# A change to a kernel

A Trainium2 kernel in Tile. Each change is traced through the code before it is run; then its result is given, and at the end why.

## The inputs

From the reference program:

~~~python
kernel_name = 'mk_conv_attn_hybrid_d4_conv_nchw128_5daa79'
~~~

The reference program's inputs, by name, type and shape:

~~~text
x: float32 [4, 128, 48, 48]
L0_conv_ln1_g: float32 [128]
L0_conv_ln1_b: float32 [128]
L0_conv_in_proj_w: float32 [512, 128]
L0_conv_conv_w: float32 [256, 1, 3, 3]
L0_conv_conv_b: float32 [256]
L0_conv_x_proj_w: float32 [4, 40, 256]
L0_conv_dt_w: float32 [4, 256, 8]
L0_conv_dt_b: float32 [4, 256]
L0_conv_A_logs: float32 [4, 256, 16]
L0_conv_Ds: float32 [4, 256]
L0_conv_outn_g: float32 [256]
L0_conv_outn_b: float32 [256]
L0_conv_out_proj_w: float32 [128, 256]
L1_conv_w_off: float32 [27, 128, 3, 3]
L1_conv_b_off: float32 [27]
L1_conv_weight: float32 [128, 128, 3, 3]
L1_conv_gamma: float32 [128]
L1_conv_beta: float32 [128]
L1_conv_run_mean: float32 [128]
L1_conv_run_var: float32 [128]
L2_attn_tok_W: float32 [128, 128]
L2_attn_tok_b: float32 [128]
L2_attn_ln1_g: float32 [8, 128]
L2_attn_ln1_b: float32 [8, 128]
L2_attn_Wq: float32 [8, 128, 128]
L2_attn_bq: float32 [8, 128]
L2_attn_Wk: float32 [8, 128, 128]
L2_attn_bk: float32 [8, 128]
L2_attn_Wv: float32 [8, 128, 128]
L2_attn_bv: float32 [8, 128]
L2_attn_Wo: float32 [8, 128, 128]
L2_attn_bo: float32 [8, 128]
L2_attn_ln2_g: float32 [8, 128]
L2_attn_ln2_b: float32 [8, 128]
L2_attn_W1: float32 [8, 128, 512]
L2_attn_b1: float32 [8, 512]
L2_attn_W2: float32 [8, 512, 128]
L2_attn_b2: float32 [8, 128]
L2_attn_proj: float32 [8, 44, 16]
L2_attn_enc_lin_W: float32 [128, 10]
L2_attn_enc_lin_b: float32 [10]
L2_attn_dec_lin_W: float32 [10, 128]
L2_attn_dec_lin_b: float32 [128]
L2_ffn_gate_w: float32 [64, 128]
L2_ffn_gate_b: float32 [64]
L2_ffn_weight1: float32 [64, 129, 512]
L2_ffn_weight2: float32 [64, 513, 128]
L3_attn_qkv_w: float32 [384, 128]
L3_attn_qkv_b: float32 [384]
L3_attn_out_w: float32 [128, 128]
L3_attn_out_b: float32 [128]
L3_ffn_gate_w: float32 [64, 128]
L3_ffn_gate_b: float32 [64]
L3_ffn_weight1: float32 [64, 129, 512]
L3_ffn_weight2: float32 [64, 513, 128]
~~~

## The kernel

This version passes the check below. Parts that the changes do not touch are left out, as marked.

~~~python
from contextlib import ExitStack
import numpy as np
import concourse.bass as bass
import concourse.tile as tile
from concourse import mybir
from concourse.masks import make_identity
F32 = mybir.dt.float32
I32 = mybir.dt.int32
AF = mybir.ActivationFunctionType
ALU = mybir.AluOpType
AX = mybir.AxisListType
PSUM = bass.MemoryType.PSUM
DRAM = bass.MemoryType.DRAM
P = 128
NB = 4
C = 128
HW = 48
L = HW * HW
NT = L // P
BLK = 384
NBLK = L // BLK
G3 = BLK // P
DI = 256
ND = DI // P
NS = 16
NR = 8
NK = 4
CH = 768
# ... lines 29 to 39 left out
FCH = -(-NH2 * NF // P)
VW = DH2 + 1
# ... lines 42 to 45 left out
TOPK = 8
# ... lines 47 to 49 left out
DH3 = C // NH3
NP3 = NH3 // 2
# ... lines 52 to 55 left out
class Env:
    def __init__(self, ctx, tc):
        self.tc, self.nc = tc, tc.nc
        nc = self.nc
        self.const = ctx.enter_context(tc.tile_pool(name="const", bufs=1))
        self.ident = self.const.tile([P, P], F32, name="ident")
# ... lines 62 to 75 left out
CT = 512
HBUF = 3
HB = BLK // 2
def _layer0(ctx, env, dr, io, table, offs):
    nc, tc, ident = env.nc, env.tc, env.ident
    cp = ctx.enter_context(tc.tile_pool(name="l0c", bufs=1))
    wp = ctx.enter_context(tc.tile_pool(name="l0w", bufs=1))
    sp = ctx.enter_context(tc.tile_pool(name="l0s", bufs=2))
# ... lines 84 to 86 left out
    py = ctx.enter_context(tc.tile_pool(name="l0y", bufs=1, space=PSUM))
# ... lines 88 to 113 left out
    one = cp.tile([P, 1], F32, name="one")
# ... lines 115 to 118 left out
    nc.vector.reduce_sum(dsum, Ds, axis=AX.X)
# ... lines 120 to 264 left out
    def prepare(x, before_it):
        k, at = x.k, x.at
# ... lines 267 to 281 left out
        def projected(s):
            nc.scalar.copy(t["xd"][:, bass.ts(s, BLK)], t.pop("pp"))
            if s == CH // BLK - 1:
                x.rows = dr.tile([NS, CH], F32, name="rows", bufs=2)
# ... lines 286 to 303 left out
        def parts(s, d):
# ... lines 305 to 330 left out
        def total(d, which):
# ... lines 332 to 375 left out
    def spread(x, n):
# ... lines 377 to 396 left out
    def times_b(x, n, engine):
        if engine is nc.gpsimd:
            h = sp.tile([P, ND, CH], F32, name="h", bufs=HBUF)
            x.__dict__.setdefault("h", {})[n] = h
            own = slice(x.ct, x.ct + CT)
            nc.gpsimd.tensor_mul(h[:, 1, own], x.du[:, 1, own], x.rB[n][:, own])
        elif engine is nc.vector:
            own = slice(x.cv, x.cv + CH - CT)
            b = x.rB.pop(n)[:, own].unsqueeze(1).to_broadcast([P, ND, CH - CT])
            nc.vector.tensor_mul(x.h[n][:, :, own], x.du[:, :, own], b)
# ... lines 407 to 416 left out
    def scan(x, n, d, part=None):
        h, da = x.h[n][:, d, :], x.dA[n, d]
        b, first = h, 0.0
        if x.before is not None:
            first = x.before.carry[:, d, n : n + 1]
        if part == 0:
            own = slice(x.ct, x.ct + CT)
            h, da, b = h[:, own], da[:, own], b0
        elif part == 1:
            own = slice(x.cv, x.cv + CH - CT)
            i = CT - 1 if x.k < 2 else CH - CT
            first = h[:, i : i + 1]
            h, da = h[:, own], da[:, own]
# ... lines 430 to 435 left out
    def keep(x, n):
        if x.ci < NCH - 1:
            end = CH - 1 if x.k < 2 else 0
            nc.gpsimd.tensor_copy(x.carry[:, :, n : n + 1], x.h[n][:, :, end : end + 1])
    def turn(x, n, q):
        tt = ps.tile([P, 2, DI], F32, name="ps", tag="ps")
        for m in range(2):
            for d in range(ND):
                nc.tensor.transpose(
                    tt[:, m, bass.ts(d, P)], x.h[n][:, d, bass.ts(2 * q + m, P)], ident
# ... lines 446 to 452 left out
    def back(x, n, q):
        for m in range(2):
            hs = x.hs.pop((n, q, m))
            for d in range(ND):
                nc.tensor.matmul(
                    yp[:, q, (2 * d + m) * P : (2 * d + m + 1) * P],
                    hs[:, bass.ts(d, P)],
                    ident,
# ... lines 461 to 466 left out
    def take(x, q):
        if q == 0:
            x.ys = sp.tile([P, ND, CH], F32, name="ys", bufs=1)
        nc.scalar.copy(
            x.ys[:, :, q * 2 * P : (q + 1) * 2 * P],
            yp[:, q, :].rearrange("p (d f) -> p d f", d=ND),
        )
    def collect(x, d):
# ... lines 475 to 480 left out
        else:
            dst = y[:, d, x.at : x.at + CH]
        if x.k == 0:
            nc.vector.scalar_tensor_tensor(
                dst,
                u_hw[:, d, x.at : x.at + CH],
# ... lines 487 to 495 left out
    def after(im, j):
# ... lines 497 to 510 left out
        def turn_y(g0, g1):
            t["pt"] = pt = psum(P, g1 - g0, DI)
            for g in range(g0, g1):
                for d in range(ND):
                    nc.tensor.transpose(
                        pt[:, g - g0, bass.ts(d, P)], t["yb"][:, d, bass.ts(g, P)], ident
                    )
        def turned(g0, g1):
            if g0 == 0:
                t["yt"] = sp.tile([P, G3, DI], F32, name="yt", bufs=1)
            nc.scalar.copy(t["yt"][:, g0:g1, :], t.pop("pt"))
            if g1 == G3:
                t["first"], t["second"] = standardise(t["yt"])
        def back_y(d):
            t["pt"] = pt = psum(P, BLK)
            for g in range(G3):
                nc.tensor.transpose(pt[:, bass.ts(g, P)], t["yt"][:, g, bass.ts(d, P)], ident)
        def normed(d):
# ... lines 529 to 534 left out
            nc.scalar.activation(
                t["yn"][:, d, :],
                t.pop("pt"),
# ... lines 538 to 550 left out
        def gate_out(d):
            if d == 0:
                t["z"] = sp.tile([P, ND, BLK], F32, name="yb" if banks else "yt", bufs=1)
            nc.scalar.copy(t["z"][:, d, :], t.pop("pz"))
# ... lines 555 to 565 left out
        def added():
            nc.vector.tensor_add(t["xb"], t["xb"], t.pop("po"))
            nc.gpsimd.tensor_copy(rows_of(pads[0], j), by_row(t["xb"]))
        def to_table():
            t["pt"] = pt = psum(P, G3, P)
            for g in range(G3):
                nc.tensor.transpose(pt[:, g, :], t["xb"][:, bass.ts(g, P)], ident)
        def out():
            xt = sp.tile([P, G3, C], F32, name="xt")
            nc.scalar.copy(xt, t.pop("pt"))
            nc.sync.dma_start(im.tok[cols, :].rearrange("(g p) c -> p g c", p=P), xt)
            if j == NBLK - 1:
# ... lines 578 to 606 left out
    def offsets(im, j):
        t = {}
        def own(*shape):
            return pu.tile(list(shape), F32, name="pu", tag="pu") if banks else psum(*shape)
        def third(i, n):
            if n == 0:
                t["pp"] = own(NOFF, HB)
            taps(t["pp"], woT, pads[0], 2 * j + i, 3 * n, 3 * n + 3)
        def rows(i):
# ... lines 616 to 622 left out
            nc.scalar.activation(
                t["fo"][:, bass.ts(i, HB)], t.pop("pp"), AF.Identity, bias=bo
            )
        def turn():
            t["pt"] = pt = own(P, G3, NOFF)
            for g in range(G3):
                nc.tensor.transpose(
                    pt[:, g, :], t["fo"][:, bass.ts(g, P)], ident[:NOFF, :NOFF]
                )
        def out():
            ft = sp.tile([P, G3, NOFF], F32, name="ft")
            nc.vector.tensor_copy(ft, t.pop("pt"))
            i0 = im.b * NT + j * G3
            nc.sync.dma_start(offs[:, i0 : i0 + G3, :], ft)
        return [
# ... lines 638 to 640 left out
            lambda: (rows(0), third(1, 0)),
            lambda: third(1, 1),
            lambda: third(1, 2),
            lambda: rows(1),
# ... lines 645 to 647 left out
    def post(im):
        if banks:
            lists = [f(im, j) for f in (after, offsets) for j in range(NBLK)]
            starts = [6 * j for j in range(NBLK)]
            starts += [9 * j + 23 for j in range(NBLK)]
            return merged(lists, starts)
        return merged([after(im, j) for j in range(NBLK)], 18) + chained(
            [offsets(im, j) for j in range(NBLK)]
        )
    images = [Image(b) for b in range(NB)]
    pieces = [Piece(images[b], *p) for b in range(NB) for p in PIECES]
# ... lines 659 to 663 left out
    class Lane:
        def __init__(self, items, places):
            self.items, self.places, self.at, self.done = items, places, 0, 0
        def go(self):
            self.at += 1
            while self.done * self.places < len(self.items) * min(self.at, self.places):
                self.items[self.done]()
                self.done += 1
    with tc.manual_schedule(engines=ORDERED):
        free = [(pf, "pf"), (ps, "ps"), (ps, "ps")]
        banks += free
        for s in pre(images[0]):
# ... lines 676 to 681 left out
        for g in range(2):
            do(spread, g)
# ... lines 684 to 692 left out
        for g in range(len(pieces) * NS + 2):
# ... lines 694 to 697 left out
            if (p, n) == (0, 5) and b < NB:
                if b:
                    items = post(images[b - 1])
# ... lines 701 to 707 left out
            if (p, n) == (5, 0) and b + 1 < NB:
                lanes["image"] = Lane(pre(images[b + 1]), 3 * 6 * NS)
# ... lines 710 to 715 left out
            do(spread, g + 2)
# ... lines 717 to 721 left out
            if ended:
                take(ended, 2)
            do(turn, g - 1, 2)
            do(back, g - 1, 0)
            if ending:
                take(ending, 0)
            fill()
            do(back, g - 1, 1)
            if ending:
                take(ending, 1)
# ... lines 732 to 742 left out
        for s in post(images[-1]):
            s()
def layer1(env, io, table, offs, T):
    with ExitStack() as ctx:
        _layer1(ctx, env, io, table, offs, T)
def _layer1(ctx, env, io, table, offs, T):
    nc, tc, ident = env.nc, env.tc, env.ident
    cp = ctx.enter_context(tc.tile_pool(name="l1c", bufs=1))
    sp = ctx.enter_context(tc.tile_pool(name="l1s", bufs=2))
    ps = ctx.enter_context(tc.tile_pool(name="l1p", bufs=3, space=PSUM))
    po = ctx.enter_context(tc.tile_pool(name="l1o", bufs=2, space=PSUM))
# ... lines 754 to 757 left out
    def row(name):
        t = cp.tile([P, C], F32, name=name)
        nc.scalar.dma_start(t, io[name].to_broadcast([P, C]))
# ... lines 761 to 770 left out
    for b in range(NB):
# ... lines 772 to 804 left out
        for i in range(NT):
            sT = sp.tile([P, TAPS, P], F32, name="sT")
            for t0 in range(0, TAPS, 3):
                pt = ps.tile([P, 3, P], F32, name="pt")
                for t in range(t0, t0 + 3):
                    g = sp.tile([P, 4 * C], F32, name="g", bufs=8)
                    j = i * TAPS + t
                    nc.gpsimd.indirect_dma_start(
# ... lines 813 to 815 left out
                        in_offset=bass.IndirectOffsetOnAxis(ap=idx[:, j : j + 1], axis=0),
                    )
                    gw = sp.tile([P, 4, C], F32, name="gw", bufs=4)
                    nc.vector.tensor_mul(
                        gw,
                        g.rearrange("p (q c) -> p q c", c=C),
                        wq[:, i, t, :].unsqueeze(2).to_broadcast([P, 4, C]),
                    )
                    for q in range(4):
                        nc.tensor.matmul(
                            pt[:, t - t0, :], gw[:, q, :], ident, start=q == 0, stop=q == 3
# ... lines 827 to 832 left out
            nc.scalar.activation(T[:, b * NT + i, :], out, AF.Relu)
def normed_T(env, sp, ps, src, mean, rstd, i0, out, scale=1.0, bias=None):
# ... lines 835 to 847 left out
    for g in range(G3):
        nc.tensor.transpose(pt[:, bass.ts(g, P)], xn[:, g, :], env.ident)
    if bias is None:
# ... lines 851 to 853 left out
def layer2(env, io, T):
    with ExitStack() as ctx:
        _layer2(ctx, env, io, T)
NBL = NB * NBLK
# ... lines 858 to 862 left out
def _layer2(ctx, env, io, T):
    nc, tc, ident, ones = env.nc, env.tc, env.ident, env.ones_row
    cp = ctx.enter_context(tc.tile_pool(name="l2c", bufs=1))
    wp = ctx.enter_context(tc.tile_pool(name="l2w", bufs=2))
    bp = ctx.enter_context(tc.tile_pool(name="l2b", bufs=3))
    sp = ctx.enter_context(tc.tile_pool(name="l2s", bufs=2))
    dr = ctx.enter_context(tc.tile_pool(name="l2d", bufs=1, space=DRAM))
    ps = ctx.enter_context(tc.tile_pool(name="l2p", bufs=7, space=PSUM))
    pcp = ctx.enter_context(tc.tile_pool(name="l2pc", bufs=1, space=PSUM))
# ... lines 872 to 878 left out
    cos = load("l2_cos", [P, L])
    sin = load("l2_sin", [P, L])
    sq_sum = load("l2_sqsum", [P, NH2])
    own = load("l2_own", [P, FCH, NH2, VW])
# ... lines 883 to 887 left out
    nc.sync.dma_start(dec_b[:, 0, :], io["l2_dec_b"].to_broadcast([P, C]))
    tok_w = load("l2_tok_w", [P, C])
    tok_b = cp.tile([P, 1, C], F32, name="tok_b")
    nc.sync.dma_start(tok_b[:, 0, :], io["l2_tok_b"].to_broadcast([P, C]))
# ... lines 892 to 898 left out
    h = T
    kept = dr.tile([P, NB * NT, C], F32, name="kept")
    def chunk(c):
        return slice(c * P, min((c + 1) * P, NF * NH2))
    def at(b, j):
        return slice(b * NT + j * G3, b * NT + (j + 1) * G3)
# ... lines 905 to 933 left out
    def transposed(xn, pt):
        for g in range(G3):
            nc.tensor.transpose(pt[:, bass.ts(g, P)], xn[:, g, :], ident)
    pe = bp.tile([P, NT, C], F32, name="dk")
    nc.scalar.dma_start(pe, io["l2_pe"])
    nc.gpsimd.tensor_add(pe, pe, tok_b.to_broadcast([P, NT, C]))
    st1 = []
    for b in range(NB):
        first = stats()
        for j in range(NBLK):
            nc.sync.dma_start(kept[:, at(b, j), :], h[:, at(b, j), :])
# ... lines 945 to 947 left out
        for j in range(NBLK):
# ... lines 949 to 955 left out
            nc.vector.tensor_add(h[:, at(b, j), :], pp, pe[:, j * G3 : (j + 1) * G3, :])
            measure(st1[b], b, j)
        finish(st1[b], 0, NT)
    def weights(i):
# ... lines 960 to 967 left out
        w["rows"] = weight("rows", [1, 2, C])
        w["col"] = lambda c: cols[:, i, c : c + 1]
        return w
    def prepare(w):
# ... lines 972 to 977 left out
        rows = w["rows"]
        pb = psum(1, C)
        nc.tensor.matmul(pb, w["col"](BV), w["wo"], start=True, stop=True)
        nc.vector.tensor_add(rows[:, 0, :], rows[:, 0, :], pb)
        pb = psum(P, 2, C)
        nc.tensor.matmul(pb, ones, rows.rearrange("p r c -> p (r c)"), start=True, stop=True)
        w["bias"] = wp.tile([P, 2, C], F32, name="bias")
        nc.scalar.copy(w["bias"], pb)
    def biased(w, r, b, j):
        hb = h[:, at(b, j), :]
        nc.gpsimd.tensor_add(hb, hb, w["bias"][:, r : r + 1, :].to_broadcast([P, G3, C]))
    def rotated(w, name, b0, b1, xT, j):
        a = bass.ts(j, BLK)
        pa, pb = psum(P, BLK), psum(P, BLK)
        nc.tensor.matmul(pa, w[name], xT, start=True, stop=True)
        nc.tensor.matmul(pb, w[name + "r"], xT, start=True, stop=True)
# ... lines 994 to 996 left out
        nc.vector.scalar_tensor_tensor(q, pa, b0, cos[:, a], op0=ALU.add, op1=ALU.mult)
        nc.scalar.activation(sq, pa, AF.Square, bias=b0)
        nc.vector.scalar_tensor_tensor(r, pb, b1, sin[:, a], op0=ALU.add, op1=ALU.mult)
        nc.gpsimd.tensor_add(q, q, r)
        return q, sq
    class Layer:
        def __init__(self, i, first):
# ... lines 1004 to 1006 left out
            self.second = [stats() for b in range(NB)]
            self.after = [stats() for b in range(NB)]
            self.image = [{} for b in range(NB)]
            self.block = {}
    def block(y, n):
        b, j = divmod(n, NBLK)
# ... lines 1013 to 1017 left out
    def k1(y, n):
        t, s, b, j = block(y, n)
        col = y.w["col"]
        if j % (NBLK // 2) == 0:
            s.setdefault("dk", []).append(bp.tile([P, NT // 2, NH2 * NF], F32, name="dk"))
            s.setdefault("v", []).append(bp.tile([P, NT // 2, NH2, VW], F32, name="v"))
        if j == 0:
            s["kmax"] = sp.tile([P, NT, NH2], F32, name="kmax")
            s["xs"] = sp.tile([P, NBLK], F32, name="xs")
# ... lines 1027 to 1041 left out
    def k3(y, n):
        t, s, b, j = block(y, n)
        t0 = j * G3 % (NT // 2)
        dk, v = s["dk"][2 * j // NBLK], s["v"][2 * j // NBLK]
# ... lines 1046 to 1054 left out
        for g in range(G3):
# ... lines 1056 to 1059 left out
            nc.vector.reduce_max(
                s["kmax"][:, i, :], pd.rearrange("p (h m) -> p h m", m=NF), axis=AX.X
            )
        for g in range(G3):
            nc.vector.tensor_mul(
                vt[:, g, :, :DH2],
                pv[:, g, :C].rearrange("p (h d) -> p h d", d=DH2),
                vt[:, g, :, DH2:].to_broadcast([P, NH2, DH2]),
            )
    def largest_keys(s):
        km = sp.tile([P, NH2], F32, name="km")
        top = sp.tile([NH2, 1], F32, name="top")
        wide = sp.tile([NH2, NH2], F32, name="wide")
        s["kall"] = sp.tile([P, NH2], F32, name="kall")
        def tokens():
            nc.vector.reduce_max(km, s["kmax"].rearrange("p t h -> p h t"), axis=AX.X)
            xs = sp.tile([P, 1], F32, name="xs1")
            nc.vector.reduce_sum(xs, s["xs"], axis=AX.X)
# ... lines 1078 to 1081 left out
        def partitions():
            pt = psum(NH2, P)
            nc.tensor.transpose(pt, km, ident)
            nc.vector.reduce_max(top, pt, axis=AX.X)
            nc.vector.tensor_scalar(
                wide, ident[:NH2, :NH2], top, -1.0, op0=ALU.mult, op1=ALU.mult
            )
        def spread():
            pt = psum(P, NH2)
            nc.tensor.matmul(pt, ones8, wide, start=True, stop=True)
# ... lines 1092 to 1094 left out
        return [wait, wait, partitions, spread]
# ... lines 1096 to 1099 left out
    def context(y, s, c):
# ... lines 1101 to 1114 left out
        nc.vector.tensor_mul(s["kv"][:n, c, :], out, own[:n, c].rearrange("p h d -> p (h d)"))
    def q0(y, n):
        t, s, b, j = block(y, n)
        col = y.w["col"]
        t["q"], t["qsq"] = rotated(y.w, "wq", col(BQ), col(BQS), t.pop("xT"), j)
    def q1(y, n):
        t, s, b, j = block(y, n)
        for g in range(G3):
# ... lines 1123 to 1127 left out
            mx = sp.tile([P, NH2], F32, name="mx", bufs=4)
            nc.vector.reduce_max(mx, dd, axis=AX.X)
            nc.vector.tensor_add(mx, mx, pd[:, NH2 * NF :])
            e = e_bufs[g][:, : NH2 * NF]
            nc.vector.tensor_sub(
                e.rearrange("p (h m) -> p h m", m=NF),
                dd,
                mx.unsqueeze(2).to_broadcast([P, NH2, NF]),
            )
            nc.scalar.activation(e, e, AF.Exp)
    def q2(y, n):
        t, s, b, j = block(y, n)
        t["eT"] = []
        for g in range(G3):
            pt = psum(P, FCH, P)
            for c in range(FCH):
                nc.tensor.transpose(pt[:, c, :], e_bufs[g][:, bass.ts(c, P)], ident)
# ... lines 1145 to 1147 left out
    def q3(y, n):
# ... lines 1149 to 1164 left out
        nc.vector.tensor_mul(
            t["o"].rearrange("p g (h d) -> p (g h) d", d=DH2),
            pnv[:, :, :DH2],
            rd.to_broadcast([P, G3 * NH2, DH2]),
# ... lines 1169 to 1175 left out
    def q5(y, n):
# ... lines 1177 to 1182 left out
        nc.vector.tensor_add(h[:, at(b, j), :], h[:, at(b, j), :], pp)
# ... lines 1184 to 1205 left out
    def f3(y, n):
# ... lines 1207 to 1217 left out
        nc.vector.tensor_add(h[:, at(b, j), :], h[:, at(b, j), :], pp)
# ... lines 1219 to 1224 left out
    def m0(y, n):
# ... lines 1226 to 1229 left out
        transposed(h[:, at(b, j), :], pt)
# ... lines 1231 to 1240 left out
    def m2(y, n):
# ... lines 1242 to 1247 left out
        nc.vector.tensor_add(h[:, at(b, j), :], pp, dec_b.to_broadcast([P, G3, C]))
# ... lines 1249 to 1261 left out
    def whole(y, n):
        if n % NBLK == NBLK - 1:
            s = y.image[n // NBLK]
# ... lines 1265 to 1267 left out
    def some(count):
        for _ in range(count):
            if pieces:
                pieces.pop(0)()
# ... lines 1272 to 1304 left out
    for b in range(NB):
        for j in range(NBLK):
            t = sp.tile([P, G3, C], F32, name="r")
            nc.sync.dma_start(t, kept[:, at(b, j), :])
            th = sp.tile([P, G3, C], F32, name="eT", bufs=G3)
            nc.scalar.activation(th, h[:, at(b, j), :], AF.Tanh)
            nc.vector.tensor_add(T[:, at(b, j), :], t, th)
def experts(env, io, pre, T, out=None):
    with ExitStack() as ctx:
        _experts(ctx, env, io, pre, T, out)
def _experts(ctx, env, io, pre, T, final):
    nc, tc, ident = env.nc, env.tc, env.ident
    cp = ctx.enter_context(tc.tile_pool(name=pre + "c", bufs=1))
    wp = ctx.enter_context(tc.tile_pool(name=pre + "w", bufs=4))
    sp = ctx.enter_context(tc.tile_pool(name=pre + "s", bufs=2))
    ps = ctx.enter_context(tc.tile_pool(name=pre + "p", bufs=8, space=PSUM))
    w1_io, w2_io = io[pre + "w1"], io[pre + "w2"]
    npair = NB // 2
# ... lines 1323 to 1333 left out
    xh = cp.tile([P, NB * NT, C], F32, name="xh")
    G = cp.tile([P, npair, L], F32, name="G")
    pooled = cp.tile([P, NE, QC], F32, name="pooled")
    nc.gpsimd.memset(pooled, 0.0)
    oT = cp.tile([P, NB, NE], F32, name="oT")
    image = [{} for b in range(NB)]
    def measure(b):
        t = image[b]
        def tiles(i0):
            if i0 == 0:
                t["st"] = sp.tile([P, NT, nc.vector.BN_STATS_DIM], F32, name="st")
                t["mv"] = sp.tile([P, NT, nc.vector.BN_AGGR_DIM], F32, name="mv", bufs=NB)
                t["rstd"] = sp.tile([P, NT], F32, name="rstd", bufs=NB)
                t["shift"] = sp.tile([P, NT], F32, name="shift", bufs=NB)
            for i in range(i0, i0 + G3):
                nc.vector.bn_stats(out=t["st"][:, i, :], in_=T[:, b * NT + i, :])
# ... lines 1350 to 1358 left out
    def gates(q):
        t = {}
        def norm(j):
            for r in range(2):
                b = 2 * q + r
                m = image[b]
                for g in range(G3):
                    i = j * G3 + g
                    src, dst = T[:, b * NT + i, :], xh[:, b * NT + i, :]
# ... lines 1368 to 1380 left out
        def turn(j):
            t[j] = []
            for r in range(2):
                pt = psum(P, BLK)
                for g in range(G3):
                    i = (2 * q + r) * NT + j * G3 + g
                    nc.tensor.transpose(pt[:, bass.ts(g, P)], xh[:, i, :], ident)
# ... lines 1388 to 1393 left out
        def project(j):
            pg = psum(P, BLK)
            for r, xT in enumerate(t.pop(j)):
# ... lines 1397 to 1400 left out
        def step(j):
            if j + 1 < NBLK:
                norm(j + 1)
            if 0 <= j < NBLK:
# ... lines 1405 to 1407 left out
        return [lambda j=j: step(j) for j in range(-1, NBLK + 1)]
    def select(q):
        p = G[:, q, :]
        t = {}
        def largest():
            t["top"] = sp.tile([P, TOPK], F32, name="top")
            nc.vector.max(out=t["top"], in_=p)
            t["mx"] = sp.tile([P, 1], F32, name="mx")
            nc.vector.tensor_scalar_mul(t["mx"], t["top"][:, :1], -1.0)
        def exps():
            t["total"] = sp.tile([P, 1], F32, name="total")
            nc.scalar.activation(t["top"], t["top"], AF.Exp, bias=t["mx"])
            nc.scalar.activation(p, p, AF.Exp, bias=t["mx"], accum_out=t["total"])
        def rest():
            nc.vector.reciprocal(t["total"], t["total"])
            t["rest"] = sp.tile([P, L], F32, name="rest", bufs=1)
            nc.vector.match_replace(
                out=t["rest"], in_to_replace=t["top"], in_values=p, imm_value=0.0
            )
            t["GT"] = sp.tile([P, NT, P], F32, name="GT", bufs=1)
        def keep(j):
            a = bass.ts(j // 2, 2 * BLK)
            if j % 2 == 0:
                nc.vector.tensor_sub(p[:, a], p[:, a], t["rest"][:, a])
                nc.vector.tensor_scalar_mul(p[:, a], p[:, a], t["total"])
            pt = psum(P, G3, P)
            for g in range(G3):
                nc.tensor.transpose(pt[:, g, :], p[:, bass.ts(j * G3 + g, P)], ident)
# ... lines 1436 to 1448 left out
        return (
            [largest, exps, rest]
            + [lambda j=j: keep(j) for j in range(NBLK)]
            + [lambda r=r: pool(r) for r in range(2)]
        )
    class Group:
# ... lines 1455 to 1462 left out
        def own(self, g):
            e = self.e0 + g
            return ident[:NE, e : e + 1].to_broadcast([NE, QC])
        def hidden(self):
# ... lines 1467 to 1475 left out
            for g in range(EG):
                nc.tensor.matmul(
                    ph[g * QC : (g + 1) * QC, :], self.own(g), b1, start=False, stop=True
# ... lines 1479 to 1481 left out
        def turned(self):
            pt = psum(P, NHC, P)
            for c in range(NHC):
                nc.tensor.transpose(pt[:, c, :], self.h[:, :, c], ident)
            self.hT = sp.tile([P, NHC, P], F32, name="hT")
            nc.vector.tensor_copy(self.hT, pt)
        def output(self):
# ... lines 1489 to 1498 left out
            for g in range(EG):
                nc.tensor.matmul(
                    po[g * QC : (g + 1) * QC, :], self.own(g), b2, start=False, stop=True
# ... lines 1502 to 1504 left out
        def keep(self):
            pt = psum(P, EG, QC)
            nc.tensor.transpose(pt.rearrange("p g t -> p (g t)"), self.o4, ident)
            nc.vector.tensor_copy(
                oT[:, :, self.e0 : self.e0 + EG].rearrange("p b e -> p e b"), pt[:, :, :NB]
            )
    def turn_T(tT, n):
        pt = psum(P, BLK)
        for g in range(G3):
            nc.tensor.transpose(pt[:, bass.ts(g, P)], T[:, n * G3 + g, :], ident)
# ... lines 1515 to 1525 left out
    with tc.manual_schedule(engines=ORDERED):
# ... lines 1527 to 1531 left out
        if final is not None:
            tT = cp.tile([P, NB * L], F32, name="tT", tag="xh")
        last, turns = None, 0
        for n in range(NE // EG + 1):
# ... lines 1536 to 1544 left out
            while tT is not None and turns * (NE // EG) < NB * NBLK * n:
# ... lines 1546 to 1548 left out
        for q in range(npair):
            pt = psum(P, C)
            both_oT = oT[:, 2 * q : 2 * q + 2, :].rearrange("p b e -> p (b e)")
            nc.tensor.transpose(pt, both_oT, ident)
            o = sp.tile([P, C], F32, name="o")
            nc.scalar.copy(o, pt)
            halves = [slice(r * NE, (r + 1) * NE) for r in range(2)]
            for j in range(NBLK):
                pp = [psum(P, BLK) for r in range(2)]
                if final is None:
# ... lines 1559 to 1565 left out
                                stop=True,
                            )
                    for r in range(2):
                        i0 = (2 * q + r) * NT + j * G3
                        dst = T[:, i0 : i0 + G3, :].rearrange("p g c -> p (g c)")
                        nc.vector.tensor_add(dst, dst, pp[r])
                    continue
                for r, half in enumerate(halves):
                    nc.tensor.matmul(
                        pp[r], o[half, :], G[half, q, bass.ts(j, BLK)], start=True, stop=True
                    )
                for r in range(2):
                    b = 2 * q + r
                    res = sp.tile([P, BLK], F32, name="res", tag=f"xT{r}")
                    nc.vector.tensor_add(res, tT[:, bass.ts(b * NBLK + j, BLK)], pp[r])
                    nc.sync.dma_start(final[b][:, bass.ts(j, BLK)], res)
# ... lines 1582 to 1587 stand in the diff
    cp = ctx.enter_context(tc.tile_pool(name="l3c", bufs=1))
    bp = ctx.enter_context(tc.tile_pool(name="l3b", bufs=2))
# ... lines 1590 to 1596 stand in the diff
        nc.sync.dma_start(t, io[name])
        return t
    def psum(*shape):
        return ps.tile(list(shape), F32, name="ps", tag="ps")
    w_qk = load("l3_wqk", [P, 2, NP3, P])
    b_qk = load("l3_bqk", [P, 2, NP3])
    w_v = load("l3_wv", [P, C])
    v_b = load("l3_v_b", [P, 1])
    oT_w = load("l3_owT", [P, C])
    o_b = load("l3_ob", [1, C])
    bias = cp.tile([P, 1, C], F32, name="bias")
    later = load("l3_later", [P, P])
    spread = [cp.tile([P, G3, P], F32, name=f"spread{i}") for i in range(NP3)]
    values = [cp.tile([P, NT, NH3, 2 * DH3], F32, name=f"v{i}") for i in range(2)]
    class Image:
        def __init__(self, b):
            self.b = b
            self.T = T[:, b * NT : (b + 1) * NT, :]
            self.v = values[b % 2]
    def normed(im):
        t = {}
        def some(g0):
            if g0 == 0:
# ... lines 1620 to 1622 left out
                im.q = bp.tile([P, NP3, L], F32, name="q")
                im.k = bp.tile([P, NP3, L], F32, name="k")
            for g in range(g0, g0 + G3):
                nc.vector.bn_stats(out=t["st"][:, g, :], in_=im.T[:, g, :])
# ... lines 1627 to 1631 left out
    def prepare(im, j):
        at = bass.ts(j, BLK)
        t = {}
        def norm():
            t["xn"] = sp.tile([P, G3, C], F32, name="xn")
            for g in range(G3):
                i = j * G3 + g
                nc.vector.tensor_scalar(
                    t["xn"][:, g, :],
                    im.T[:, i, :],
# ... lines 1642 to 1646 left out
        def turn():
            own = im.T[:, j * G3 : (j + 1) * G3, :]
            nc.gpsimd.tensor_add(own, own, bias.to_broadcast([P, G3, C]))
            pt = psum(P, BLK)
            for g in range(G3):
                nc.tensor.transpose(pt[:, bass.ts(g, P)], t["xn"][:, g, :], ident)
            t["xT"] = sp.tile([P, BLK], F32, name="xT")
            nc.scalar.copy(t["xT"], pt)
        def project(s, p):
            pq = psum(P, BLK)
            nc.tensor.matmul(pq, w_qk[:, s, p, :], t["xT"], start=True, stop=True)
            if s:
                nc.scalar.activation(
                    im.k[:, p, at], pq, AF.Identity, bias=b_qk[:, s, p : p + 1]
                )
            else:
                nc.vector.tensor_scalar(
                    im.q[:, p, at],
                    pq,
                    b_qk[:, s, p : p + 1],
                    DH3**-0.5,
                    op0=ALU.add,
                    op1=ALU.mult,
                )
        def value():
            pv = psum(P, G3, C)
            for g in range(G3):
                nc.tensor.matmul(
                    pv[:, g, :], t["xT"][:, bass.ts(g, P)], w_v, start=True, stop=True
                )
            nc.scalar.copy(
                im.v[:, j * G3 : (j + 1) * G3, :, :DH3],
                pv.rearrange("p g (h d) -> p g h d", d=DH3),
            )
# ... lines 1681 to 1724 stand in the diff
            for g in range(G3):
                nc.tensor.matmul(pp[:, g, :], oT[:, bass.ts(g, P)], oT_w, start=True, stop=True)
            dst = im.T[:, j * G3 : (j + 1) * G3, :]
            nc.vector.tensor_add(dst, dst, pp)
        return project
    class Block:
        def __init__(self, im, j, p):
            self.im, self.j, self.p = im, j, p
            self.last = (j + 1) * G3 - 1
    def scores(x, t):
        g0 = max(t - x.j * G3, 0)
        cols = slice(g0 * P, BLK)
        sc = pb.tile([P, 2, 512], F32, name="scT")
        for r in range(2):
            rows = slice(r * 64, r * 64 + 64)
            nc.tensor.matmul(
                sc[:, r, cols],
                x.im.k[rows, x.p, bass.ts(t, P)],
                x.im.q[rows, x.p, x.j * BLK + g0 * P : (x.j + 1) * BLK],
# ... lines 1744 to 1747 left out
        nc.scalar.activation(pT[:, :, cols], sc[:, :, cols], AF.Exp)
        if t >= x.j * G3:
            own = pT[:, :, g0 * P : (g0 + 1) * P]
            nc.gpsimd.affine_select(
                out=own,
                in_=own,
# ... lines 1754 to 1760 left out
    def weighed(x, t):
        g0 = max(t - x.j * G3, 0)
        cols = slice(g0 * P, BLK)
        if t == 0:
            x.out = po.tile([P, BLK], F32, name="out")
        pT = x.pT.pop(t)
# ... lines 1767 to 1774 left out
        if t == x.last:
# ... lines 1776 to 1779 left out
            for r in range(2):
                for i in range(2):
                    ch, at = (2 * x.p + r) * DH3, r * 64 + i * DH3
                    nc.sync.dma_start(
                        x.im.sums[i][ch : ch + DH3, :], raw[at : at + DH3, :]
# ... lines 1785 to 1801 left out
    for s in spread:
        nc.gpsimd.memset(s, 0.0)
    for v in values:
        nc.gpsimd.memset(v, 1.0)
    images = [Image(b) for b in range(NB)]
    blocks = [Block(im, j, p) for im in images for j in range(NBLK) for p in range(NP3)]
    def preparation(im):
        return normed(im) + [s for j in range(NBLK) for s in prepare(im, j)]
    def run(steps):
        for s in steps:
            s()
    with tc.manual_schedule(engines=ORDERED):
        pr = psum(1, C)
        nc.tensor.matmul(pr, v_b, oT_w, start=True, stop=True)
        nc.vector.tensor_add(o_b, o_b, pr)
        pr = psum(P, C)
# ... lines 1818 to 1824 stand in the diff
        for i, x in enumerate(blocks):
# ... lines 1826 to 1842 stand in the diff
                if others and (t % 2 == 0 or n < 7):
                    others.pop(0)()
                waiting.append((x, t))
                if len(waiting) > UNIT_LAG:
                    y, s = waiting.pop(0)
# ... lines 1848 to 1859 stand in the diff
                doing += divide(y)
        run(doing)
def program(tc, io, out):
    with ExitStack() as ctx:
        env = Env(ctx, tc)
        nc = tc.nc
        with ExitStack() as conv:
            dr = conv.enter_context(tc.tile_pool(name="dr", bufs=1, space=DRAM))
            table = dr.tile([NB * TROWS, 4 * C], F32, name="table")
            offs = dr.tile([P, NB * NT, NOFF], F32, name="offs")
            layer0(env, dr, io, table, offs)
            state = ctx.enter_context(tc.tile_pool(name="state", bufs=1))
            T = state.tile([P, NB * NT, C], F32, name="T")
            layer1(env, io, table, offs, T)
        layer2(env, io, T)
        experts(env, io, "f2_", T)
        layer3(env, io, T)
        experts(env, io, "f3_", T, out)
def positions(dim):
# ... lines 1879 to 1881 left out
    s = np.arange(L, dtype=np.float32)[:, None] * inv[None, :].astype(np.float32)
    return np.sin(s), np.cos(s)
def constants():
    n, c = np.arange(L), np.arange(C)
# ... lines 1886 to 1891 left out
    own = np.zeros((FCH * P, NH2, VW), np.float32)
    for h in range(NH2):
        own[h * NF : (h + 1) * NF, h] = 1.0
    eps = np.zeros((NH2, VW), np.float32)
    eps[:, DH2] = L * EPSF
    return {
        "l1_grid": grid.reshape(2, NT, P, TAPS).transpose(2, 0, 1, 3),
        "l2_sin": np.tile(np.repeat(sin, 2, axis=1), (1, NH2)).T * sign[:, None],
        "l2_cos": np.tile(np.repeat(cos, 2, axis=1), (1, NH2)).T,
        "l2_pe": np.concatenate(positions(C), axis=1).reshape(NT, P, C).transpose(1, 0, 2),
# ... lines 1902 to 1904 left out
        "l2_own": own.reshape(FCH, P, NH2, VW).transpose(1, 0, 2, 3),
        "l2_eps": eps.reshape(1, NH2 * VW),
        "l3_later": np.where(c[:, None] < c, np.float32(NEG), np.float32(0.0)),
    }
def layout(i):
    def chunks(a):
        a = a.reshape(a.shape[:-1] + (ND, P))
        return a.transpose((a.ndim - 1, a.ndim - 2) + tuple(range(a.ndim - 2)))
    def swapped(a):
        return a.reshape(a.shape[:-1] + (C // 2, 2))[..., ::-1].reshape(a.shape)
    l0 = {k[8:]: v for k, v in i.items() if k.startswith("L0_conv_")}
    l1 = {k[8:]: v for k, v in i.items() if k.startswith("L1_conv_")}
    l2 = {k[8:]: v for k, v in i.items() if k.startswith("L2_attn_")}
    l3 = {k[8:]: v for k, v in i.items() if k.startswith("L3_attn_")}
    perm = [*range(0, 2 * TAPS, 2), *range(1, 2 * TAPS, 2), *range(2 * TAPS, NOFF)]
    cols = [l2["ln1_g"], l2["ln1_b"], l2["bq"], swapped(l2["bq"]), l2["bk"], swapped(l2["bk"])]
    cols += [l2["bv"], l2["ln2_g"], l2["ln2_b"]]
    cols += [l2["b1"][:, f : f + P] for f in range(0, DFF, P)]
    proj = np.zeros((NL, C, NH2 * NF), np.float32)
# ... lines 1924 to 1934 stand in the diff
        "l0_ln_g": l0["ln1_g"][:, None],
        "l0_ln_b": l0["ln1_b"][:, None],
        "l0_ipT": l0["in_proj_w"].T,
        "l0_cw": l0["conv_w"].reshape(ND, P, TAPS).transpose(1, 0, 2),
        "l0_cb": chunks(l0["conv_b"]),
        "l0_xpT": chunks(l0["x_proj_w"]),
        "l0_dtT": l0["dt_w"].transpose(2, 0, 1),
        "l0_dtb": chunks(l0["dt_b"]),
        "l0_Al": l0["A_logs"].reshape(NK, ND, P, NS).transpose(2, 1, 0, 3),
        "l0_Ds": chunks(l0["Ds"]),
        "l0_og": chunks(l0["outn_g"]),
        "l0_ob": chunks(l0["outn_b"]),
        "l0_opT": l0["out_proj_w"].T.reshape(ND, P, C).transpose(1, 0, 2),
        "l1_woT": l1["w_off"].reshape(NOFF, C, TAPS)[perm].transpose(1, 2, 0),
        "l1_bo": l1["b_off"][perm][:, None],
        "l1_w": l1["weight"].reshape(C, C, TAPS).transpose(1, 2, 0),
# ... lines 1951 to 1964 left out
        "l2_w2": l2["W2"].reshape(NL, DFF // P, P, C).transpose(0, 2, 1, 3),
        "l3_wqk": w_qk,
        "l3_bqk": b_qk,
        "l3_wv": l3["qkv_w"][2 * C :].T,
        "l3_v_b": l3["qkv_b"][2 * C :, None],
        "l3_owT": l3["out_w"].T,
        "l3_ob": l3["out_b"][None],
# ... lines 1972 to 1976 left out
    for pre, name in (("f2_", "L2_ffn_"), ("f3_", "L3_ffn_")):
        o[pre + "gate_w"] = i[name + "gate_w"].T
# ... lines 1979 to 1982 left out
def kernel(**inputs):
# ... lines 1984 to 1992 left out
    out = nc.dram_tensor("out", (NB, C, L), F32, kind="ExternalOutput").ap()
# ... lines 1994 to 1996 left out
    return r.results[0]["out"].reshape(NB, C, HW, HW)
~~~

## The check

Each version is built for the chip and then run in the instruction-level simulator with its race detector on. The run must end, and the outputs must be finite and agree with the reference within bounds. A version can fail by a data race, a semaphore race, a deadlock, NaN or inf, wrong values, a read of memory that it has not written, or a refusal by the build. The simulator fills memory that was never written with NaN and refuses most reads of bytes that still belong to an earlier tile. Tile gives a tile its slot at its first write; tiles of one tag take their slots in the order in which the code first writes them, while other ready work may be reordered; a deadlock over slots is found when the kernel is built. The race detector takes semaphore waits and drains, with what follows from them, as order. Queue order serves between TensorE's matmuls and transposes, except in the row-tile case below; on another engine it does not order a compute instruction's write after an earlier compute instruction's read, whatever the distance. It also counts as data races, when nothing orders them, two engines on one PSUM bank and 32-partition quadrant, reads included; two matmuls from different row tiles of one tiling mode into one bank and quadrant; and two Pool instructions in which different Q7 cores both read or both write the same 16 partitions, the cores being counted from each operand's start partition. A wait on an engine's compute instruction covers its earlier compute instructions. Most reads of SBUF or PSUM bytes last written under another tensor's name are refused, padding included.

## Change 1, to the kernel above

~~~diff
--- before.py
+++ after.py
@@ -1582,6 +1582,7 @@
 def layer3(env, io, T):
     with ExitStack() as ctx:
         _layer3(ctx, env, io, T)
+KW = 512
 UNIT_LAG = 3
 def _layer3(ctx, env, io, T):
     nc, tc, ident = env.nc, env.tc, env.ident
@@ -1590,7 +1591,7 @@
     sp = ctx.enter_context(tc.tile_pool(name="l3s", bufs=2))
     ps = ctx.enter_context(tc.tile_pool(name="l3p", bufs=1, space=PSUM))
     pa = ctx.enter_context(tc.tile_pool(name="l3a", bufs=1, space=PSUM))
-    pb = ctx.enter_context(tc.tile_pool(name="l3x", bufs=2, space=PSUM))
+    pb = ctx.enter_context(tc.tile_pool(name="l3x", bufs=1, space=PSUM))
     po = ctx.enter_context(tc.tile_pool(name="l3o", bufs=1, space=PSUM))
     def load(name, shape):
         t = cp.tile(shape, F32, name=name)
@@ -1681,44 +1682,48 @@
         return [norm, turn] + [
             lambda s=s, p=p: project(s, p) for s in range(2) for p in range(NP3)
         ] + [value]
-    def largest(im, j, p):
-        neg = spread[p]
+    def largest(im, j):
         t = {}
         def part(i, s):
             n = (i + 1) * P
-            at, end = s * 512, min(s * 512 + 512, n)
+            at, end = s * KW, min(s * KW + KW, n)
             if s == 0:
-                t["mx"] = sp.tile([P, 2, 5], F32, name="mx")
-            sc = pa.tile([P, 2, 512], F32, name="sc")
-            for r in range(2):
-                rows = slice(r * 64, r * 64 + 64)
-                nc.tensor.matmul(
-                    sc[:, r, : end - at],
-                    im.q[rows, p, bass.ts(i, P)],
-                    im.k[rows, p, at:end],
-                    start=True,
-                    stop=True,
-                )
+                t["mx"] = sp.tile([P, 2, NP3, -(-L // KW)], F32, name="mx")
+            sc = pa.tile([P, 2, NP3, KW], F32, name="sc")
+            for p in range(NP3):
+                for r in range(2):
+                    r0 = r * 64 + p * DH3
+                    rows = slice(r0, r0 + DH3)
+                    nc.tensor.matmul(
+                        sc[:, r, p, : end - at],
+                        im.q[rows, p, bass.ts(i, P)],
+                        im.k[rows, p, at:end],
+                        start=True,
+                        stop=True,
+                    )
             if end == n:
-                own = sc[:, :, n - P - at : n - at]
-                nc.vector.tensor_add(own, own, later.unsqueeze(1).to_broadcast([P, 2, P]))
-            nc.vector.reduce_max(t["mx"][:, :, s], sc[:, :, : end - at], axis=AX.X)
+                own = sc[:, :, :, n - P - at : n - at]
+                mask = later.unsqueeze(1).unsqueeze(1).to_broadcast([P, 2, NP3, P])
+                nc.vector.tensor_add(own, own, mask)
+            nc.vector.reduce_max(t["mx"][:, :, :, s], sc[:, :, :, : end - at], axis=AX.X)
             if end == n:
-                top = sp.tile([P, 2], F32, name="top")
-                nc.vector.reduce_max(top, t["mx"][:, :, : s + 1], axis=AX.X)
-                nc.vector.tensor_scalar_mul(neg[:, i - j * G3, DH3 :: 2 * DH3], top, -1.0)
-        def take():
+                top = sp.tile([P, 2, NP3], F32, name="top")
+                nc.vector.reduce_max(top, t["mx"][:, :, :, : s + 1], axis=AX.X)
+                for p in range(NP3):
+                    neg = spread[p][:, i - j * G3, (1 - p) * DH3 :: 2 * DH3]
+                    nc.vector.tensor_scalar_mul(neg, top[:, :, p], -1.0)
+        def take(p):
             pm = psum(P, BLK)
             for g in range(G3):
-                nc.tensor.transpose(pm[:, bass.ts(g, P)], neg[:, g, :], ident)
+                nc.tensor.transpose(pm[:, bass.ts(g, P)], spread[p][:, g, :], ident)
             at = bass.ts(j, BLK)
             nc.vector.tensor_add(im.q[:, p, at], im.q[:, p, at], pm)
         parts = [
             lambda i=i, s=s: part(i, s)
             for i in range(j * G3, (j + 1) * G3)
-            for s in range(-(-(i + 1) * P // 512))
+            for s in range(-(-(i + 1) * P // KW))
         ]
-        return parts, take
+        return parts, lambda: [take(p) for p in range(NP3)]
     def output(im, j, oT):
         def project():
             pp = psum(P, G3, C)
@@ -1818,7 +1823,7 @@
         nc.tensor.matmul(pr, env.ones_row, o_b, start=True, stop=True)
         nc.scalar.copy(bias[:, 0, :], pr)
         run(normed(images[0]) + prepare(images[0], 0))
-        parts, take = largest(images[0], 0, 0)
+        parts, take = largest(images[0], 0)
         run(parts + [take])
         others = [s for j in range(1, NBLK) for s in prepare(images[0], j)]
         waiting, done, doing = [], [], []
@@ -1826,17 +1831,19 @@
             n = x.last + 1
             if x.j == 0 and x.p == 0 and x.im.b + 1 < NB:
                 others += preparation(images[x.im.b + 1])
-            following = blocks[i + 1] if i + 1 < len(blocks) else None
-            parts, take = largest(following.im, following.j, following.p) if following else ([], None)
-            if following and following.im is x.im and x.im.b == 0:
-                need = (NBLK - 1 - following.j) * (2 + 2 * NP3 + 1)
-                need += 0 if x.im.b + 1 == NB else len(preparation(images[1]))
-                while len(others) > need:
-                    others.pop(0)()
-            total = len(parts)
+            following = blocks[i + NP3] if i + NP3 < len(blocks) else None
+            if x.p == 0:
+                parts, take = largest(following.im, following.j) if following else ([], None)
+                total, units = len(parts), 0
+                if following and following.im is x.im and x.im.b == 0:
+                    need = (NBLK - 1 - following.j) * (2 + 2 * NP3 + 1)
+                    need += 0 if x.im.b + 1 == NB else len(preparation(images[1]))
+                    while len(others) > need:
+                        others.pop(0)()
             for t in range(n):
                 scores(x, t)
-                while parts and (total - len(parts)) * max(n - 1, 1) < total * (t + 1):
+                units += 1
+                while parts and (total - len(parts)) * (NP3 * n - 1) < total * units:
                     parts.pop(0)()
                 if doing:
                     doing.pop(0)()
@@ -1848,12 +1855,13 @@
                     weighed(y, s)
                     if s == y.last and y.p == NP3 - 1:
                         doing += divide(y)
-            run(parts)
-            if following and following.im is not x.im:
-                run(others)
-                others = []
-            if take:
-                take()
+            if x.p == NP3 - 1:
+                run(parts)
+                if following and following.im is not x.im:
+                    run(others)
+                    others = []
+                if take:
+                    take()
         for y, s in waiting:
             weighed(y, s)
             if s == y.last and y.p == NP3 - 1:
@@ -1924,11 +1932,14 @@
     for h in range(NH2):
         proj[:, h * DH2 : (h + 1) * DH2, h * NF : (h + 1) * NF] = l2["proj"].transpose(0, 2, 1)
     w_qk = np.zeros((C, 2, NP3, 2, 2, DH3), np.float32)
-    w_qk[:, :, :, :, 0] = l3["qkv_w"][: 2 * C].T.reshape(C, 2, NP3, 2, DH3)
+    wide = l3["qkv_w"][: 2 * C].T.reshape(C, 2, NP3, 2, DH3)
+    for p in range(NP3):
+        w_qk[:, :, p, :, p] = wide[:, :, p]
     w_qk = w_qk.reshape(C, 2, NP3, P)
     b_qk = np.zeros((2, NP3, 2, 2, DH3), np.float32)
-    b_qk[:, :, :, 0] = l3["qkv_b"][: 2 * C].reshape(2, NP3, 2, DH3)
-    b_qk[1, :, :, 1, 0] = 1.0
+    for p in range(NP3):
+        b_qk[:, p, :, p] = l3["qkv_b"][: 2 * C].reshape(2, NP3, 2, DH3)[:, p]
+        b_qk[1, p, :, 1 - p, 0] = 1.0
     b_qk = b_qk.reshape(2, NP3, P).transpose(2, 0, 1)
     o = {
         "x": i["x"].reshape(NB, C, L),
~~~

### Trace

1. The hunks, in order.
- `KW = 512`: a name for the key chunk width.
- Pool `l3x` (`pb`, tag `scT`, `[P, 2, 512]` fp32) goes from `bufs=2` to `bufs=1`.
- `largest` loses `p`. `mx` becomes `[P, 2, NP3, 5]`, `sc` in `pa` becomes `[P, 2, NP3, KW]`, the matmuls read 32-row slices at `r0`, `top` is `[P, 2, NP3]`, the `spread[p]` column moves, and `take` loops over `p`.
- The first call becomes `largest(images[0], 0)`.
- Main loop: `following = blocks[i + NP3]`, parts are built only at `x.p == 0`, and pacing goes by `units`.
- The tail (`run(parts)`, `run(others)`, `take()`) runs only at `x.p == NP3 - 1`.
- Host layout: head data of pair `p` moves to half `p` of each 64-row group, the ones row to half `1 - p`.

2. Constants. `NH3` is left out. The reshape `w_qk` of `(C, 2, NP3, 2, 2, DH3)` to `(C, 2, NP3, P)` needs 4·DH3 = 128, so DH3 = 32, NH3 = 4, NP3 = 2. L = 2304, NT = 18, NBLK = 6, G3 = 3, and `-(-2304 // 512)` = 5, which matches the old constant 5.

3. Does PSUM still fit? Before: `ps` 1 bank, `sc` 4 KiB = 2 banks, `scT` 2 × 2 = 4 banks, `out` 1 bank, total 8. After: `ps` 1, `sc` 2·2·512·4 = 8192 bytes = 4 banks, `scT` 2, `out` 1, total 8 banks = 16384 bytes. It fits exactly, if the left-out lines add no PSUM tag; the old total of 8 left no room for one.

4. Can the single `scT` slot deadlock? `scores` writes `sc[:, r, cols]` and the printed reader is `nc.scalar.activation(pT[:, :, cols], sc[:, :, cols], AF.Exp)`, in the same call. The next `scores` waits for that Exp, which stands earlier in program order. The Exp needs a `pT` slot; that allocation is left out, and the number of `pT` tiles alive is set by `UNIT_LAG`, which is unchanged. No later instruction is needed to free `scT`, so no cycle forms.

5. Layout of q and k. Row index is r·64 + half·32 + d. For p = 0, data lie in rows 0-31 and 64-95, and k has 1.0 in rows 32 and 96 from `b_qk[1, p, :, 1 - p, 0]`. For p = 1, data lie in rows 32-63 and 96-127, ones in rows 0 and 64. `neg` is `spread[p][:, g, (1 - p) * DH3 :: 2 * DH3]`: columns 32, 96 for p = 0 and columns 0, 64 for p = 1. After the transpose in `take` these are the q rows that face the ones rows of k. `top[:, :, p]` has two elements, r = 0 and 1, in that order. `scores` contracts `slice(r * 64, r * 64 + 64)`, which holds both halves, so it still yields q·k minus the maximum. The assignment `w_qk[:, :, p, :, p] = wide[:, :, p]` has shape (C, 2, 2, DH3) on both sides, and `b_qk[:, p, :, p]` has (2, 2, DH3) on both.

6. Are the new matmul operands legal? `r0` takes 0, 64 for p = 0 and 32, 96 for p = 1. Both `im.q[rows, ...]` and `im.k[rows, ...]` start at `r0`, with K = 32, M = 128, N ≤ 512. The Trainium skill, "TensorE: Matmul & The Clock Gate", allows row tile positions 0, 32, 64 and 96 that match the operands' start partition, and reports four K = 32 row tiles running together. Each output is at most 512 fp32, so one bank.

7. Do two row tiles share a bank? `sc[:, r, p, :]` starts at byte (2r + p)·2048, so bank index 2r + p of the tile. Row tile 0 goes to bank 0, tile 64 to bank 2, tile 32 to bank 1, tile 96 to bank 3. The Trainium skill, "PSUM — Partial Sum Buffer", forbids different row tiles in one bank at once; here the four banks are distinct. Across parts, `pa` has one slot, the same tile position maps to the same bank every time, and the new tile waits for the `reduce_max` of the previous one. With `start=True` in separate banks no accumulation bits interfere. The readers of `sc` are all on VectorE.

8. Vector operands. `own` is `[P, 2, 2, 128]` fp32 in PSUM with `mask` from SBUF: one PSUM input, three free dims, 4-byte write. `reduce_max` reads `sc[:, :, :, : end - at]`, all written by the four matmuls. Trips: i = 0, n = 128, s = 0, `own` is 0:128. i = 4, n = 640: s = 0 covers 0:512, s = 1 covers 512:640 with `own` 0:128. i = 17, n = 2304: s = 4 covers 2048:2304, `own` 128:256, and `mx[..., :5]` has been written by s = 0..4. Since n is a multiple of 128, the diagonal block never straddles a chunk. No unwritten column is read.

9. `spread` reuse. Both tiles are zeroed by `nc.gpsimd.memset(s, 0.0)`, and only two fixed columns of each are ever rewritten. The parts for block j + 1 write them after `take` of block j read them, in program order on `cp` tiles that Tile tracks. `take` uses `psum` twice on one slot; the first `pm` is freed by its `tensor_add` before the second is written.

10. Main loop indices. `blocks` has 4·6·2 = 48 entries, `p` innermost. At i = 0, `following` is blocks[2], image 0, j = 1. At i = 10 (j = 5) it is blocks[12], image 1, j = 0. At i = 46 and 47 it is None; `parts, take` become `([], None)` at i = 46 and persist. At i = 11 `following` is blocks[13], another image, so `run(others)` still fires. Pacing: j = 0 has n = 3, total = 5 (i = 3 gives one part, i = 4 and 5 two each), divisor 5, so one part per unit over units 1-5. All parts precede `take`, which precedes the scores of both pairs of block j + 1. `take` writes q columns of block j + 1 only; parts read data rows only.

11. Are q and k of block j + 1 written before the parts in image 0? At i = 0, `others` holds 5·7 = 35 steps plus `preparation(images[1])`; `need` is 4·7 plus the same length, so 7 steps run, which is `prepare(images[0], 1)` with both pairs. Later blocks follow likewise, from the front of the list.

12. Image change: the parts for the next image's j = 0 now start at (j = 5, p = 0), unit 1, not at p = 1, and `run(others)` comes after `run(parts)`. Is `prepare(next, 0)` already issued? Pops follow `t % 2 == 0 or n < 7`: 3, 6, 5, 6, 8 per block for j = 0..4, twice each, 56 in all. For image 0 the first 35 are its own, leaving at least 21 for image 1. Those must cover `normed` plus 7 steps. The list of `normed` is left out; `some(g0)` steps by G3, six calls, so the bound holds unless `normed` exceeds 14 steps. At i = 8 the forced drain would clear any of image 0's steps still left. For later images the pops all go to the next image. The margin closes this.

13. Weighing. No fault follows from the printed lines. The riskiest new access is the four 32-row matmuls into one `sc` tile, closed by `sc = pa.tile([P, 2, NP3, KW], F32, name="sc")` with KW = 512, one bank per row tile. What stays open is the builder's handling of start partition 96 and the length of `normed`, neither printed. The forecast is a pass.

Verdict before the run: it passes the check (chance of passing: 72 in 100).

### Result

The version passed the check. It also gave the right result on a Trainium2 chip.

## Why change 1 passed

A near version failed with a data race:

~~~text
PsumBankConflict: PSUM bank conflict (core 0): PE WRITE(sc_101014) and the earlier PE WRITE(sc_101014) both use PSUM bank 1, partitions 0-31, and nothing orders them: the earlier instruction is PE instruction #43307 and engine PE is only synchronized with PE instructions through #43303. PSUM collision: two Tensor Engine matmuls from different row tiles (stationary operands at SBUF partitions 0 and 32, tiling mode 32x128) write the same PSUM bank quadrant (partitions 0-127 and 0-127) without ordering. The PE array runs different row tiles of one tiling mode concurrently; on trn2 this is NRT error 1004 (PSUM_COLLISION) at 4 or more fp32 columns per matmul and silently wrong sums at 1-2 columns [cut]
~~~

From that version to this one:

~~~diff
--- before.py
+++ after.py
@@ -1583,5 +1583,5 @@
     with ExitStack() as ctx:
         _layer3(ctx, env, io, T)
-KW = 256
+KW = 512
 UNIT_LAG = 3
 def _layer3(ctx, env, io, T):
@@ -1592,5 +1592,5 @@
     ps = ctx.enter_context(tc.tile_pool(name="l3p", bufs=1, space=PSUM))
     pa = ctx.enter_context(tc.tile_pool(name="l3a", bufs=1, space=PSUM))
-    pb = ctx.enter_context(tc.tile_pool(name="l3x", bufs=2, space=PSUM))
+    pb = ctx.enter_context(tc.tile_pool(name="l3x", bufs=1, space=PSUM))
     po = ctx.enter_context(tc.tile_pool(name="l3o", bufs=1, space=PSUM))
     def load(name, shape):
@@ -1689,5 +1689,5 @@
             at, end = s * KW, min(s * KW + KW, n)
             if s == 0:
-                t["mx"] = sp.tile([P, 2, NP3, L // KW], F32, name="mx")
+                t["mx"] = sp.tile([P, 2, NP3, -(-L // KW)], F32, name="mx")
             sc = pa.tile([P, 2, NP3, KW], F32, name="sc")
             for p in range(NP3):
~~~

The weakest place is the four matmuls in `part`. They take 32-row operands at `r0 = r * 64 + p * DH3`, partitions 0, 64, 32 and 96, and all write one tile, `sc = pa.tile([P, 2, NP3, KW], F32, name="sc")`. The deciding rule is in the Trainium skill, "PSUM — Partial Sum Buffer": different row tiles may not write one bank at once, and software must keep them apart. The message states the same rule.

`KW = 512` keeps it right. Slice `sc[:, r, p, :]` starts at byte (2r + p)·2048, so each row tile owns a bank.

With `KW = 256` the step is 1024 bytes. Slices r = 0, p = 0 and r = 0, p = 1 then lie in one bank, and these are the message's "stationary operands at SBUF partitions 0 and 32", both writing `sc_101014`. The tiles at 64 and 96 would share the other bank; no run shows that pair. The matmul lines are the same in both versions, so only the width protects them.

The wider `sc` takes 4 banks instead of 2, and `l3x` at `bufs=1` gives 2 back: 1 + 4 + 2 + 1 = 8. With `bufs=2` the sum is 10 (not run).

The trace in hindsight. Step 7 decided it: offset (2r + p)·2048 gives the four row tiles four banks, and the near version fails where that offset halves. Step 3's count of 8 banks supports it.

Some steps rested on left-out lines: step 2 derived `NH3` from a reshape, step 3 assumed no further PSUM tag, step 4 did not have the `pT` allocation, and step 12 guessed the length of `normed`. The pass settles those doubts for this version, and the build and the chip run settle the doubt of step 13 about start partition 96.

To carry over. When a change makes matmuls from different row tiles write slices of one PSUM tile, compute each slice's byte offset and check that no two row tiles land in the same 2 KiB bank and quadrant. Then recount the banks over all PSUM pools.
